# A change to a kernel

A Trainium2 kernel in Tile for eight cores. Each change is traced through the code before it is run; then its result is given, and at the end why.

## The inputs

From the reference program:

~~~python
kernel_name = 'mk_adaln_attn_ffn_d1_seqx_r8_fb44ea'
~~~

The reference program's inputs, by name, type and shape, before any split over the cores:

~~~text
x: bfloat16 [64, 32, 512]
cond_128: bfloat16 [64, 128]
fside_S_0: bfloat16 [32]
L0_cond_W0: bfloat16 [128, 128]
L0_cond_b0: bfloat16 [128]
L0_cond_W1: bfloat16 [128, 128]
L0_cond_b1: bfloat16 [128]
L0_cond_W2: bfloat16 [128, 8]
L0_cond_b2: bfloat16 [8]
L0_cond_weight: bfloat16 [8, 32, 32, 1]
L0_cond_bias_k: bfloat16 [8, 32]
L0_attn_Wq: bfloat16 [512, 512]
L0_attn_Wkv: bfloat16 [512, 32]
L0_attn_Wo: bfloat16 [512, 512]
L0_cond2_weight: bfloat16 [32, 8, 9]
L0_cond2_c_weight: bfloat16 [32, 128]
L0_ffn_W_org: bfloat16 [512, 512]
L0_ffn_lora_down: bfloat16 [8, 512, 64]
L0_ffn_lora_up: bfloat16 [8, 64, 512]
L0_ffn_lora_keys: bfloat16 [8, 128]
L0_ffn_Wq: bfloat16 [128, 512]
~~~

## The kernel

This version passes the check below.

~~~python
import ml_dtypes
import numpy as np
import concourse.bass as bass
from concourse import mybir
from concourse.libnrt import PhysicalAddress, logical_to_physical_core_id
from concourse.replica_groups import get_dma_mask_from_physical
BF = mybir.dt.bfloat16
FP = mybir.dt.float32
HF = mybir.dt.float16
ACTF = mybir.ActivationFunctionType
ALU = mybir.AluOpType
AX = mybir.AxisListType
ET = mybir.EngineType
def input_shard_spec():
    return {
        "x": (("core_a", "core_b", "hbm"), None, None),
        "cond_128": (("core_a", "core_b", "hbm"), None),
    }
def _const_tables():
    p = np.arange(128)
    a = np.zeros((128, 270), np.float32)
    a[:, 0:128] = np.eye(128)
    a[:, 128:132] = (p[:, None] // 32) == np.arange(4)[None, :]
    a[:, 132:136] = 0.25 * (((p[:, None] // 16) % 4) == np.arange(4)[None, :])
    a[:, 136:140] = ((p[:, None] % 32) // 8) == np.arange(4)[None, :]
    a[:, 140:142] = ((p[:, None] // 32) % 2) == np.arange(2)[None, :]
    a[:, 142:270] = (p[:, None] % 32) == (p[None, :] % 32)
    sel = np.zeros((8, 256), np.float32)
    for t in range(2):
        sel[:, 128 * t:128 + 128 * t] = np.arange(8)[:, None] == (4 * t + p[None, :] // 32)
    slopes = np.array([(2.0 ** (-0.25)) ** (i + 1) for i in range(32)], np.float32)
    q = np.arange(32)
    rel = (q[None, :] - q[:, None]).astype(np.float32)
    bias = slopes[None, :, None] * rel[:, None, :]
    bias = np.where((q[None, :] <= q[:, None])[:, None, :], bias, -1e30)
    hi = bias.astype(ml_dtypes.bfloat16)
    lo = np.where(bias > -1e29, bias - hi.astype(np.float32), 0.0)
    b = np.zeros((128, 512), np.float32)
    for j in range(2):
        hs = [8 * n + 4 * j + i for n in (0, 2, 1, 3) for i in range(4)]
        b[64 * j:64 * j + 32] = hi.astype(np.float32)[:, hs].reshape(32, 512)
        b[64 * j + 32:64 * j + 64] = lo[:, hs].reshape(32, 512)
    def split3(z):
        r = []
        for _ in range(3):
            w = z.astype(ml_dtypes.bfloat16).astype(np.float32)
            r.append(w)
            z = z - w
        return np.stack(r)
    c = np.zeros((70, 1152), np.float32)
    for gq in range(8):
        h = 8 * (0, 2, 1, 3)[gq % 4] + 4 * (gq // 4) + p // 32
        k = p % 32
        sl = slice(128 * gq, 128 * gq + 128)
        c[0:16, sl] = np.arange(16)[:, None] == (4 * (gq % 4) + p // 32)[None, :]
        c[32:64, sl] = q[:, None] == k[None, :]
        c[64:67, sl] = split3((slopes[h] * k).astype(np.float32))
        c[67:70, sl] = split3(-slopes[h])
    c[32:64, 1024:] = np.where(q[:, None] > (p % 32)[None, :], -1e30, 0.0)
    c[64:67, 1024:] = 1.0
    c[67:70, 1024:] = (p % 32)[None, :]
    return tuple(z.astype(ml_dtypes.bfloat16) for z in (a, b, sel, c))
def kernel(tc, ins, outs):
    nc = tc.nc
    v, s, g, t_, y_ = nc.vector, nc.scalar, nc.gpsimd, nc.tensor, nc.sync
    out = outs[0]
    ta, tb, ts, tl = _const_tables()
    ca_d = nc.inline_tensor(ta, name="const_a")
    cs_d = nc.inline_tensor(ts, name="const_s")
    cb_d = nc.inline_tensor(tb, name="const_b")
    cl_d = nc.inline_tensor(tl, name="const_l")
    with (
        tc.tile_pool(name="sb", bufs=1) as sb,
        tc.tile_pool(name="psum", bufs=1, space=bass.MemoryType.PSUM) as pp,
    ):
        def sbt(name, shape, dt=BF):
            return sb.tile(shape, dt, name=name, tag=name)
        def ps(t, shape=(128, 512), dt=FP):
            return pp.tile(list(shape), dt, name=f"w{t}", tag=f"w{t}", bufs=2)
        def ps2(t):
            return pp.tile([128, 512], FP, name=f"S{t}", tag=f"S{t}", bufs=2)
        def bc(ap, dim, n):
            a = ap.unsqueeze(dim)
            sh = list(a.shape)
            sh[dim] = n
            return a.broadcast_to(sh)
        recv = [[sbt(f"recv{k}{d}", [128, 4, 256]) for d in range(2)] for k in range(4)]
        osb = [sbt(f"osb{k}", [128, 256]) for k in range(4)]
        condT, cond = sbt("condT", [128, 8]), sbt("cond", [8, 128])
        W0, W1b, W2b = sbt("W0", [128, 128]), sbt("W1b", [128, 128]), sbt("W2b", [128, 8])
        W2, fs = sbt("W2", [128, 8], FP), sbt("fs", [32, 1])
        b0, b1, b2 = sbt("b0", [1, 128]), sbt("b1", [1, 128]), sbt("b2", [1, 8])
        ca, cb, csel = sbt("ca", [128, 270]), sbt("cb", [128, 512]), sbt("csel", [8, 256])
        cl = sbt("cl", [70, 1152])
        p32, p32c = sbt("p32", [32, 8, 33]), sbt("p32c", [32, 200])
        x = [sbt(f"x{t}", [128, 512]) for t in range(2)]
        Wq, Wkv, Wo = sbt("Wq", [128, 4, 512]), sbt("Wkv", [128, 4, 32]), sbt("Wo", [128, 4, 512])
        Worg, down, up = sbt("Worg", [128, 4, 512]), sbt("down", [128, 8, 4, 64]), sbt("up", [128, 4, 512])
        Wqf, keys = sbt("Wqf", [128, 512]), sbt("keys", [8, 128])
        ones = sbt("ones", [128, 128])
        xp = [sbt(f"xp{t}", [128, 520]) for t in range(2)]
        ysr = [sbt(f"ysr{t}", [128, 4, 4, 32]) for t in range(2)]
        xr = ins["x"].rearrange("(t b) s h -> t (b s) h", t=2)
        dum = sbt("dum", [128, 1], FP)
        v.memset(dum[:], 0.0)
        v.memset(ones[:], 1.0)
        s.activation(dum[:], dum[:], ACTF.Gelu)
        y_.dma_start(out=condT[:], in_=ins["cond_128"].rearrange("b d -> d b"))
        y_.dma_start(out=W0[:], in_=ins["L0_cond_W0"][:, :])
        y_.dma_start(out=b0[:], in_=ins["L0_cond_b0"][:].unsqueeze(0))
        y_.dma_start(out=W1b[:], in_=ins["L0_cond_W1"][:, :])
        y_.dma_start(out=b1[:], in_=ins["L0_cond_b1"][:].unsqueeze(0))
        y_.dma_start(out=p32[:, :, 0:32], in_=ins["L0_cond_weight"].rearrange("k o i one -> o k (i one)"))
        y_.dma_start(out=ca[:], in_=ca_d[:, :])
        y_.dma_start(out=x[0][:], in_=xr[0])
        y_.dma_start(out=Wkv[:], in_=ins["L0_attn_Wkv"].rearrange("(c p) n -> p c n", p=128))
        y_.dma_start(out=x[1][:], in_=xr[1])
        y_.dma_start(out=cb[:], in_=cb_d[:, :])
        y_.dma_start(out=Wq[:], in_=ins["L0_attn_Wq"].rearrange("(c p) n -> p c n", p=128))
        y_.dma_start(out=cl[:], in_=cl_d[:, :])
        y_.dma_start(out=Worg[:], in_=ins["L0_ffn_W_org"].rearrange("(c p) n -> p c n", p=128))
        wor = ins["L0_attn_Wo"].rearrange("(n m e) o -> n e m o", n=2, m=4)
        for n in range(2):
            y_.dma_start(out=Wo[64 * n:64 * n + 64], in_=wor[n])
        y_.dma_start(out=down[:].rearrange("p e c r -> p e (c r)"),
                     in_=ins["L0_ffn_lora_down"].rearrange("e (p c) r -> p e (c r)", c=4))
        y_.dma_start(out=Wqf[:], in_=ins["L0_ffn_Wq"][:, :])
        y_.dma_start(out=up[:], in_=ins["L0_ffn_lora_up"].rearrange("(ch e) r o -> (e r) ch o", e=2))
        g.dma_start(out=W2b[:], in_=ins["L0_cond_W2"][:, :])
        g.dma_start(out=p32[:, :, 32], in_=ins["L0_cond_bias_k"].rearrange("k o -> o k"))
        g.dma_start(out=b2[:], in_=ins["L0_cond_b2"][:].unsqueeze(0))
        g.dma_start(out=csel[:], in_=cs_d[:, :])
        g.dma_start(out=p32c[:, 0:72], in_=ins["L0_cond2_weight"].rearrange("o i t -> o (i t)"))
        g.dma_start(out=p32c[:, 72:200], in_=ins["L0_cond2_c_weight"][:, :])
        g.dma_start(out=fs[:], in_=ins["fside_S_0"][:].unsqueeze(1))
        g.dma_start(out=cond[:], in_=ins["cond_128"][:, :])
        ident = ca[:, 0:128]
        m4, m8, mg, m2 = ca[:, 128:132], ca[:, 132:136], ca[:, 136:140], ca[:, 140:142]
        ind = ca[:, 142:270]
        with (
            tc.collective(replica_groups=[list(range(8))], shared_outs=[r[:] for k in recv for r in k], sems=8) as cc,
            tc.manual_schedule(engines={ET.PE, ET.Activation, ET.DVE, ET.Pool}),
        ):
            warm = ps2(1)
            def spin(n):
                for _ in range(n):
                    t_.matmul(warm[:, 0:128], lhsT=ones[:], rhs=ones[:], start=True, stop=True)
            spin(20)
            p1 = ps(0)
            t_.matmul(p1[:, 0:8], lhsT=W0[:], rhs=condT[:], start=True, stop=False)
            t_.matmul(p1[:, 0:8], lhsT=b0[:], rhs=ones[0:1, 0:8], start=False, stop=True)
            h1, h1h, h1l = sbt("h1", [128, 8], FP), sbt("h1h", [128, 8]), sbt("h1l", [128, 8])
            s.activation(h1h[:], p1[:, 0:8], ACTF.Gelu)
            s.activation(h1[:], p1[:, 0:8], ACTF.Gelu)
            v.tensor_tensor(h1l[:], h1[:], h1h[:], ALU.subtract)
            spin(6)
            p2 = ps(1)
            t_.matmul(p2[:, 0:8], lhsT=b1[:], rhs=ones[0:1, 0:8], start=True, stop=False)
            t_.matmul(p2[:, 0:8], lhsT=W1b[:], rhs=h1h[:], start=False, stop=False)
            t_.matmul(p2[:, 0:8], lhsT=W1b[:], rhs=h1l[:], start=False, stop=True)
            h2 = sbt("h2", [128, 8], FP)
            s.activation(h2[:], p2[:, 0:8], ACTF.Gelu)
            s.activation(dum[:], p2[:, 0:1], ACTF.Exp, scale=0.0)
            v.tensor_copy(W2[:], W2b[:])
            spin(4)
            p3 = ps(0)
            t_.matmul(p3[0:8, 0:8], lhsT=h2[:], rhs=W2[:], start=True, stop=False)
            spin(3)
            t_.matmul(p3[0:8, 0:8], lhsT=ones[0:1, 0:8], rhs=b2[:], start=False, stop=True)
            spin(2)
            prep = ps(1)
            t_.matmul(prep[:, 0:264], lhsT=ind[0:32], rhs=p32[:].rearrange("p k i -> p (k i)"), start=True, stop=True)
            lm = sbt("lm", [8, 1], FP)
            v.tensor_reduce(lm[:], p3[0:8, 0:8], AX.X, ALU.max, negate=True)
            spin(5)
            att16, ls, lr16 = sbt("att16", [8, 8], HF), sbt("ls", [8, 1], FP), sbt("lr16", [8, 1], HF)
            s.activation(att16[:], p3[0:8, 0:8], ACTF.Exp, bias=lm[:], accum_out=ls[:])
            prm = sbt("prm", [128, 8, 33])
            v.tensor_copy(prm[:].rearrange("p k i -> p (k i)"), prep[:, 0:264])
            with nc.allow_low_precision("softmax denominators in fp16, like the weights they scale"):
                v.reciprocal(lr16[:], ls[:])
            patt = ps(0)
            for t in range(2):
                t_.matmul(patt[:, 8 * t:8 * t + 8], lhsT=csel[:, 128 * t:128 * t + 128], rhs=att16[:],
                          start=True, stop=True)
            plr = ps(1)
            for t in range(2):
                t_.matmul(plr[:, t:t + 1], lhsT=csel[:, 128 * t:128 * t + 128], rhs=lr16[:],
                          start=True, stop=True)
            spin(6)
            pm = ps(1)
            t_.matmul(pm[:, 0:200], lhsT=ind[0:32], rhs=p32c[:], start=True, stop=True)
            prm2 = sbt("prm2", [128, 200])
            s.copy(prm2[:], pm[:, 0:200])
            spin(10)
            aggT, dagb = [], []
            attc = sbt("attc", [128, 18], FP)
            lrs = attc[:, 16:18]
            E = sbt("convE", [128, 9, 4, 8])
            wv = prm2[:, 0:72].rearrange("p (i t) -> p t i", i=8)
            m4r = sbt("m4r", [128, 2, 4], FP)
            for t in range(2):
                tmp = sbt(f"aggtmp{t}", [128, 8, 33], FP)
                if t == 0:
                    v.tensor_tensor(tmp[:], prm[:], bc(patt[:, 0:8], 2, 33), ALU.mult)
                    v.tensor_copy(attc[:, 0:16], patt[:, 0:16])
                    v.tensor_copy(lrs, plr[:, 0:2])
                else:
                    g.tensor_tensor(tmp[:], prm[:], bc(attc[:, 8:16], 2, 33), ALU.mult)
                    g.tensor_tensor(E[:], bc(wv, 2, 4), bc(bc(mg, 1, 9), 3, 8), ALU.mult)
                agg = sbt(f"agg{t}", [128, 33], FP)
                v.tensor_reduce(agg[:], tmp[:].rearrange("p k i -> p i k"), AX.X, ALU.add)
                if t == 0:
                    v.tensor_tensor(m4r[:], bc(m4, 1, 2), bc(lrs, 2, 4), ALU.mult)
                agt = sbt(f"agt{t}", [128, 32], FP)
                v.transpose(agt[:], agg[:, 0:32])
                ags = sbt(f"ags{t}", [128, 1], FP)
                v.tensor_tensor(ags[:], agg[:, 32:33], lrs[:, t:t + 1], ALU.mult)
                ab = sbt(f"aggT{t}", [128, 4, 32], HF)
                v.tensor_tensor(ab[:], bc(agt[:], 1, 4), bc(m4r[:, t, :], 2, 32), ALU.mult)
                aggT.append(ab)
                db = sbt(f"dagb{t}", [128, 128], HF)
                s.activation(db[:], ident, ACTF.Copy, scale=ags[:])
                dagb.append(db)
            WkR = sbt("WkR", [128, 4, 128])
            for c in range(4):
                g.tensor_copy(WkR[:, c, :].rearrange("p (h d) -> p h d", h=8), bc(Wkv[:, c, 0:16], 1, 8))
            Rm = [[sbt(f"Rm{t}{j}", [70, 128]) for j in range(2)] for t in range(2)]
            Vb = [sbt(f"Vb{t}", [128, 4, 68]) for t in range(2)]
            ETr, Wc = sbt("convET", [128, 9, 32]), sbt("Wc", [128, 9, 66])
            wsum = sbt("wsum", [128, 9], FP)
            g.dma_start(out=keys[:], in_=ins["L0_ffn_lora_keys"][:, :])
            for t in range(2):
                g.tensor_copy(Vb[t][:, :, 64:68], bc(m4, 1, 4))
                g.memset(xp[t][:, 0:4], 0.0)
                g.memset(xp[t][:, 516:520], 0.0)
            for t in range(2):
                for j in range(2):
                    g.tensor_copy(Rm[t][j][:], cl[:, 1024:1152])
            S = [None, None]
            st = [dict(), dict()]
            def stage_sb(t):
                S[t] = [ps2(t), ps2(t)]
                for hf in range(2):
                    t_.matmul(S[t][hf][:], lhsT=ind[64 * hf:64 * hf + 64],
                              rhs=cb[64 * hf:64 * hf + 64], start=True, stop=True, skip_group_check=True)
            def stage_a(t):
                cT = sbt(f"cT{t}", [128, 4, 128], HF)
                for j in range(2):
                    pcT = ps(t)
                    for k in range(2):
                        c = 2 * j + k
                        t_.matmul(pcT[:, 128 * k:128 * k + 128], lhsT=x[t][:, c * 128:(c + 1) * 128],
                                  rhs=aggT[t][:].rearrange("p b o -> p (b o)"),
                                  start=(k == 0), stop=True, skip_group_check=True)
                    t_.matmul(pcT[:, 0:256].rearrange("p (c n) -> p c n", c=2), lhsT=ones[:], rhs=bc(dagb[t][:], 1, 2),
                              start=False, stop=True, skip_group_check=True)
                    (s.copy, v.tensor_copy)[j](cT[:, 2 * j:2 * j + 2].rearrange("p c n -> p (c n)"), pcT[:, 0:256])
                st[t]["cT"] = cT
            def stage_kv(t):
                cT = st[t]["cT"]
                pkv = (ps2, ps)[t](1)
                for c in range(4):
                    t_.matmul(pkv[:, 0:128], lhsT=WkR[:, c, :], rhs=cT[:, c, :],
                              start=(c == 0), stop=(c == 3))
                for c in range(4):
                    t_.matmul(pkv[:, 128:144], lhsT=cT[:, c, :], rhs=Wkv[:, c, 16:32], start=(c == 0), stop=(c == 3))
                Kb = sbt(f"Kb{t}", [128, 4, 4, 32], HF)
                Vp = sbt(f"Vp{t}", [128, 16], HF)
                Ve = sbt(f"Ve{t}", [128, 4, 16], HF)
                v.tensor_tensor(Kb[:], bc(pkv[:, 0:128].rearrange("p (b k) -> p b k", b=4), 2, 4),
                                bc(bc(m8, 1, 4), 3, 32), ALU.mult)
                v.tensor_copy(Vp[:], pkv[:, 128:144])
                g.tensor_tensor(Ve[:], bc(Vp[:], 1, 4), bc(m4, 2, 16), ALU.mult)
                st[t].update(Ve=Ve, Kb=Kb)
            def stage_q(t, j):
                cT = st[t]["cT"]
                if j == 0:
                    st[t]["qT"] = sbt(f"qT{t}", [128, 4, 128], HF)
                pq, qT = ps(t), st[t]["qT"]
                for i in range(2):
                    n = j + 2 * i
                    for c in range(4):
                        t_.matmul(pq[:, i * 128:(i + 1) * 128], lhsT=Wq[:, c, n * 128:(n + 1) * 128],
                                  rhs=cT[:, c, :], start=(c == 0), stop=(c == 3))
                s.copy(qT[:, 2 * j:2 * j + 2].rearrange("p c n -> p (c n)"), pq[:, 0:256])
            def stage_v():
                pv = ps(1)
                Vr = sbt("Vr", [128, 2, 4, 16], HF)
                for t in range(2):
                    t_.matmul(pv[:, 64 * t:64 * t + 64], lhsT=ind, rhs=st[t]["Ve"][:].rearrange("p b d -> p (b d)"),
                              start=True, stop=True)
                s.copy(Vr[:].rearrange("p t b d -> p (t b d)"), pv[:, 0:128])
                for t in range(2):
                    g.tensor_tensor(Vb[t][:, :, 0:64].rearrange("p b (h d) -> p b h d", h=4), bc(Vr[:, t], 2, 4),
                                    bc(bc(m4, 1, 4), 3, 16), ALU.mult)
            def stage_s(t):
                qT, Kb = st[t]["qT"], st[t]["Kb"]
                for n in range(4):
                    for hf in range(2):
                        for b in range(4):
                            t_.matmul(S[t][hf][32 * b:32 * b + 32, n * 128:n * 128 + 128],
                                      lhsT=qT[64 * hf:64 * hf + 64, n, 32 * b:32 * b + 32],
                                      rhs=Kb[64 * hf:64 * hf + 64, b].rearrange("p h k -> p (h k)"),
                                      start=False, stop=True, skip_group_check=True)
            def stage_stq(t):
                qT, Kb = st[t]["qT"], st[t]["Kb"]
                ST = [ps(t), ps(t)]
                for b in range(4):
                    for j in range(2):
                        t_.matmul(ST[j][:].rearrange("p (n q) -> p n q", n=4)[:, :, 32 * b:32 * b + 32],
                                  lhsT=Kb[64 * j:64 * j + 64, b].rearrange("p h k -> p (h k)"),
                                  rhs=qT[64 * j:64 * j + 64, :, 32 * b:32 * b + 32],
                                  start=(b == 0), stop=True, skip_group_check=True)
                st[t]["ST"] = ST
                st[t]["AT"] = [sbt(f"AT{t}{j}", [128, 4, 128]) for j in range(2)]
            def stage_max(t, j):
                mx = sbt(f"mx{t}{j}", [128, 16])
                s3 = S[t][j][:].rearrange("p (h k) -> p h k", h=16)
                with nc.allow_low_precision("row max rounded to bf16"):
                    v.tensor_reduce(mx[:], s3, AX.X, ALU.max, negate=True)
                st[t][f"mx{j}"] = mx
            def stage_mt(t, j):
                mx = st[t][f"mx{j}"]
                pm = S[t][j][:, 0:64].bitcast(BF)
                t_.transpose(pm[0:16, 0:128], mx[:], ident)
                s.copy(Rm[t][j][0:16, :], pm[0:16, 0:128])
            def stage_ep(t, j):
                ST = st[t]["ST"][j]
                for k in range(4):
                    gq = 4 * j + k
                    t_.matmul(ST[:, 128 * k:128 * k + 128], lhsT=cl[:, 128 * gq:128 * gq + 128], rhs=Rm[t][j][:],
                              start=False, stop=True, skip_group_check=True)
            def stage_ea(t, j):
                s.activation(st[t]["AT"][j][:].rearrange("p g n -> p (g n)"), st[t]["ST"][j][:], ACTF.Exp)
            def stage_av(t, j):
                AT = st[t]["AT"][j]
                if j == 0:
                    st[t]["pO"] = [None, None]
                    st[t]["oT"] = sbt(f"oT{t}", [128, 4, 128])
                pO = st[t]["pO"][j] = ps2(t)
                for k in range(4):
                    for b in range(4):
                        t_.matmul(pO[32 * b:32 * b + 32, 68 * k:68 * k + 68],
                                  lhsT=AT[:, k, 32 * b:32 * b + 32], rhs=Vb[t][:, b, :],
                                  start=True, stop=True, skip_group_check=True)
            def stage_n(t, j):
                po = st[t]["pO"][j][:, 0:272].rearrange("p (g n) -> p g n", g=4)
                rD = sbt(f"rD{t}{j}", [128, 4, 4], FP)
                v.reciprocal(rD[:], po[:, :, 64:68])
                on = sbt(f"on{t}{j}", [128, 256])
                v.tensor_tensor(on[:].rearrange("p (g h d) -> p g h d", g=4, h=4),
                                po[:, :, 0:64].rearrange("p g (h d) -> p g h d", h=4), bc(rD[:], 3, 16), ALU.mult)
                st[t][f"on{j}"] = on
            def stage_ot(t, j):
                on, oT = st[t][f"on{j}"], st[t]["oT"]
                pt = ps(1, (128, 1024), BF)
                for k in range(2):
                    t_.transpose(pt[:, 128 * k:128 * k + 128], on[:, 128 * k:128 * k + 128], ident)
                s.copy(oT[:, j::2], pt[:, 0:256].rearrange("p (c n) -> p c n", c=2))
            def stage_o(t):
                oT = st[t]["oT"]
                px = ps2(t)
                for c in (0, 2, 1, 3):
                    t_.matmul(px[:], lhsT=oT[:, c, :], rhs=Wo[:, c, :], start=(c == 0), stop=(c == 3))
                v.tensor_tensor(xp[t][:, 4:516], px[:], x[t][:], ALU.add)
            def stage_conv(t):
                yT = sbt(f"yT{t}", [128, 4, 128])
                py = [ps2(t), ps2(t)]
                for c in range(4):
                    for tt in range(-1, 9):
                        for r in range(2):
                            rs = slice(64 * r, 64 * r + 64)
                            o = py[r][:, 66 * c:66 * c + 66]
                            if tt < 0:
                                t_.matmul(o, lhsT=ones[rs, :], rhs=dctx[t][rs, :], start=True, stop=False)
                            else:
                                t_.matmul(o, lhsT=xp[t][rs, c + tt:c + tt + 509:4], rhs=Wc[rs, tt, :],
                                          start=False, stop=(tt == 8))
                for r in range(2):
                    pv = py[r][:, 0:264].rearrange("p (c n) -> p c n", c=4)
                    s.copy(ysr[t][:, :, 2 * r:2 * r + 2, 0], pv[:, :, 64:66])
                    s.copy(yT[:, :, 64 * r:64 * r + 64], pv[:, :, 0:64])
                st[t]["yT"] = yT
            def stage_pc(t):
                co = st[t]["co"]
                pC = ps(t)
                for c in range(4):
                    t_.matmul(pC[:, 4 * c:4 * c + 4], lhsT=co[:, 2 * c:2 * c + 2, :].rearrange("p e r -> p (e r)"),
                              rhs=ident[:, 0:128:32], start=True, stop=True)
                Cc = sbt(f"Cc{t}", [128, 16], FP)
                v.tensor_copy(Cc[:], pC[:, 0:16])
                st[t]["Cc"] = Cc
            def stage_router(t):
                pl = ps(t)
                for c in range(4):
                    t_.matmul(pl[:, 0:8], lhsT=ysr[t][:, c].rearrange("p b o -> p (b o)"), rhs=G[:, c, :],
                              start=(c == 0), stop=(c == 3))
                st[t]["pl"] = pl
            def stage_rs(t):
                pl = st[t]["pl"]
                rm = sbt(f"rm{t}", [128, 1], FP)
                v.tensor_reduce(rm[:], pl[:, 0:8], AX.X, ALU.max, negate=True)
                re = sbt(f"re{t}", [128, 8], FP)
                rsum = sbt(f"rsum{t}", [128, 1], FP)
                s.activation(re[:], pl[:, 0:8], ACTF.Exp, bias=rm[:], accum_out=rsum[:])
                rr = sbt(f"rr{t}", [128, 1], FP)
                v.reciprocal(rr[:], rsum[:])
                st[t].update(re=re, rr=rr)
            def stage_co(t):
                re, rr = st[t]["re"], st[t]["rr"]
                co = sbt(f"co{t}", [128, 8, 64])
                v.tensor_scalar(co[:], bc(re[:], 2, 64), rr[:], None, ALU.mult)
                st[t]["co"] = co
            def stage_h(t):
                yT = st[t]["yT"]
                ph = ps(t)
                for n in range(4):
                    for c in range(4):
                        t_.matmul(ph[:, n * 128:(n + 1) * 128],
                                  lhsT=downc[:, c, n * 128:(n + 1) * 128], rhs=yT[:, c, :],
                                  start=(c == 0), stop=(c == 3))
                st[t]["ph"] = ph
            def stage_hs(t):
                ph, Cc = st[t]["ph"], st[t]["Cc"]
                hs = sbt(f"hs{t}", [128, 4, 128])
                v.tensor_tensor(hs[:].rearrange("p c (b n) -> p (c b) n", b=4),
                                ph[:].rearrange("p (cb n) -> p cb n", n=32), bc(Cc[:], 2, 32), ALU.mult)
                st[t]["hs"] = hs
            def stage_base(t):
                yT = st[t]["yT"]
                po = [ps2(t), ps2(t)]
                for c in range(4):
                    for k in range(2):
                        t_.matmul(po[k][:, 0:256], lhsT=yT[:, c, :], rhs=WoT[:, c, 256 * k:256 * k + 256],
                                  start=(c == 0), stop=(c == 3))
                st[t]["po"] = po
            def stage_add(t, k):
                v.tensor_tensor(osb[2 * t + k][:], st[t]["po"][k][:, 0:256],
                                xp[t][:, 4 + 256 * k:260 + 256 * k], ALU.add)
            def stage_out(t):
                po, hs = st[t]["po"], st[t]["hs"]
                for k in range(2):
                    cs_ = slice(256 * k, 256 * k + 256)
                    for c in range(4):
                        t_.matmul(po[k][:, 0:256], lhsT=hs[:, c, :], rhs=up[:, c, cs_],
                                  start=False, stop=True, skip_group_check=True)
            def send(pieces, first):
                for arm in tc.SwitchCoreId([ET.Pool], n=128):
                    r = arm.logical % 8
                    root = logical_to_physical_core_id(arm.logical - r, arm.pa.node_id)
                    rpa = PhysicalAddress.from_phys(root)
                    for k in pieces:
                        if r != 0:
                            cc.remote_dma(recv[k][r // 4][:, r % 4], osb[k][:], pid=rpa.pnc, routing_id=rpa.rid,
                                          dma_engine_mask=get_dma_mask_from_physical(arm.pa.phys, root),
                                          remote_sem=cc.sems[2 * k + r // 4])
                        else:
                            if first and k == pieces[0]:
                                cc.wait_entry_barrier(synchronizes=[])
                            for d in range(2):
                                tot = sum(
                                    bin(get_dma_mask_from_physical(
                                        logical_to_physical_core_id(arm.logical + q, arm.pa.node_id),
                                        arm.pa.phys)).count("1")
                                    for q in range(4 * d + (d == 0), 4 * d + 4))
                                cc.wait_inc(cc.sems[2 * k + d], tot, acquire=[recv[k][d][:]])
            cj = [sbt(f"cj{t}", [128, 128], FP) for t in range(2)]
            dctx = [sbt(f"dctx{t}", [128, 66]) for t in range(2)]
            cs = [sbt(f"cs{t}", [128, 1], FP) for t in range(2)]
            def prep_conv_b():
                v.transpose(ETr[:].rearrange("p t o -> p (t o)"), E[:].rearrange("p t a b -> p (t a b)"))
            def prep_conv_c():
                v.tensor_reduce(wsum[:], ETr[:], AX.X, ALU.add)
                g.tensor_tensor(Wc[:, :, 0:64].rearrange("p t (b o) -> p t b o", b=2), bc(ETr[:], 2, 2),
                                bc(bc(m2, 1, 9), 3, 32), ALU.mult)
                g.tensor_tensor(Wc[:, :, 64:66], bc(wsum[:], 2, 2), bc(m2, 1, 9), ALU.mult)
            def prep_ctx_a():
                pr = ps2(1)
                crep = sbt("crep", [128, 257])
                t_.matmul(pr[:, 256:257], lhsT=ind[0:32], rhs=fs[:], start=True, stop=True)
                for t in range(2):
                    t_.matmul(pr[:, 128 * t:128 * t + 128], lhsT=csel[:, 128 * t:128 * t + 128], rhs=cond[:],
                              start=True, stop=True)
                s.copy(crep[:], pr[:, 0:257])
                st[0]["fb"] = crep[:, 256:257]
                for t in range(2):
                    g.tensor_tensor(cj[t][:], crep[:, 128 * t:128 * t + 128], prm2[:, 72:200], ALU.mult)
            def prep_ctx(t):
                v.tensor_reduce(cs[t][:], cj[t][:], AX.X, ALU.add)
            def prep_dctx(t):
                g.tensor_tensor(cs[t][:], cs[t][:], st[0]["fb"], ALU.add)
                for r in range(2):
                    rs = slice(64 * r, 64 * r + 64)
                    g.tensor_scalar(dctx[t][rs, 0:64], ident[rs, rs], cs[t][rs], None, ALU.mult)
                g.tensor_scalar(dctx[t][:, 64:66], m2, cs[t][:], None, ALU.mult)
            G = sbt("G", [128, 4, 8])
            def prep_router(t):
                pk = ps(t)
                t_.matmul(pk[:, 0:8], lhsT=keys[:], rhs=ident[0:8, 0:8], start=True, stop=True)
                kT = sbt("kT", [128, 8])
                s.copy(kT[:], pk[:, 0:8])
                for c in range(4):
                    t_.matmul(pk[:, 64 + 8 * c:72 + 8 * c], lhsT=Wqf[:, c::4], rhs=kT[:], start=True, stop=True)
                s.activation(G[:].rearrange("p c e -> p (c e)"), pk[:, 64:96], ACTF.Copy,
                             scale=float(1.0 / (32.0 * np.sqrt(128.0))))
            WoT = sbt("WoT", [128, 4, 512])
            downc = sbt("downc", [128, 4, 512])
            def prep_wot_t(k):
                pw = st[0][f"pw{k}"] = ps(0, (128, 1024), BF)
                for i in range(2):
                    for oc in range(4):
                        t_.transpose(pw[:, i * 512 + oc * 128:i * 512 + (oc + 1) * 128], Worg[:, oc, 2 * k + i::4], ident)
            def prep_wot_e(k, i, eng):
                eng(WoT[:, 2 * k + i, :], st[0][f"pw{k}"][:, 512 * i:512 * i + 512])
            stage_a(0)
            stage_sb(0)
            prep_conv_b()
            stage_a(1)
            stage_kv(0)
            prep_conv_c()
            stage_q(0, 0)
            stage_q(0, 1)
            stage_kv(1)
            for t in range(2):
                g.memset(ysr[t][:], 0.0)
            stage_q(1, 0)
            stage_s(0)
            stage_q(1, 1)
            stage_max(0, 0)
            stage_max(0, 1)
            prep_ctx_a()
            stage_v()
            stage_sb(1)
            stage_mt(0, 0)
            stage_stq(0)
            stage_s(1)
            stage_mt(0, 1)
            stage_ep(0, 0)
            stage_max(1, 0)
            stage_max(1, 1)
            stage_ea(0, 0)
            stage_ep(0, 1)
            stage_stq(1)
            stage_mt(1, 0)
            stage_ea(0, 1)
            stage_ep(1, 0)
            stage_av(0, 0)
            stage_mt(1, 1)
            prep_wot_t(0)
            stage_ea(1, 0)
            stage_ep(1, 1)
            stage_n(0, 0)
            stage_av(0, 1)
            prep_wot_t(1)
            stage_ea(1, 1)
            stage_n(0, 1)
            stage_ot(0, 0)
            stage_av(1, 0)
            stage_n(1, 0)
            stage_ot(0, 1)
            stage_av(1, 1)
            stage_n(1, 1)
            for t in range(2):
                prep_ctx(t)
            prep_dctx(0)
            stage_o(0)
            stage_ot(1, 0)
            stage_ot(1, 1)
            for c in range(4):
                g.tensor_copy(downc[:, c, :].rearrange("p (e r) -> p e r", e=8), down[:, :, c, :])
            prep_dctx(1)
            prep_wot_e(0, 0, s.copy)
            prep_wot_e(0, 1, s.copy)
            stage_o(1)
            prep_wot_e(1, 0, s.copy)
            prep_wot_e(1, 1, s.copy)
            stage_conv(0)
            prep_router(0)
            stage_conv(1)
            stage_router(0)
            stage_rs(0)
            stage_co(0)
            stage_h(0)
            stage_pc(0)
            stage_base(0)
            stage_hs(0)
            stage_router(1)
            stage_rs(1)
            stage_out(0)
            stage_add(0, 0)
            stage_co(1)
            stage_add(0, 1)
            send([0, 1], True)
            stage_h(1)
            stage_pc(1)
            stage_base(1)
            stage_hs(1)
            stage_out(1)
            stage_add(1, 0)
            stage_add(1, 1)
            send([2, 3], False)
        o4 = out.rearrange("(r t b) s h -> t (b s) r h", r=8, t=2)
        for arm in tc.SwitchCoreId([ET.SP], n=128):
            if arm.logical % 8 == 0:
                for k in range(4):
                    t, lo_ = k // 2, 256 * (k % 2)
                    hi_ = lo_ + 256
                    y_.dma_start(out=o4[t][:, 0, lo_:hi_], in_=osb[k][:])
                    y_.dma_start(out=o4[t][:, 1:4, lo_:hi_], in_=recv[k][0][:, 1:4])
                    y_.dma_start(out=o4[t][:, 4:8, lo_:hi_], in_=recv[k][1][:])
~~~

## The check

Each version is built for the chip and then run in the instruction-level simulator with its race detector on. The run must end, and the outputs must be finite and agree with the reference within bounds. A version can fail by a data race, a semaphore race, a deadlock, NaN or inf, wrong values, a read of memory that it has not written, or a refusal by the build. The simulator fills memory that was never written with NaN and refuses most reads of bytes that still belong to an earlier tile. Tile gives a tile its slot at its first write; tiles of one tag take their slots in the order in which the code first writes them, while other ready work may be reordered; a deadlock over slots is found when the kernel is built.

## Change 1, to the kernel above

~~~diff
--- before.py
+++ after.py
@@ -192,7 +192,7 @@
             t_.matmul(pm[:, 0:200], lhsT=ind[0:32], rhs=p32c[:], start=True, stop=True)
             prm2 = sbt("prm2", [128, 200])
             s.copy(prm2[:], pm[:, 0:200])
-            spin(10)
+            spin(8)
             aggT, dagb = [], []
             attc = sbt("attc", [128, 18], FP)
             lrs = attc[:, 16:18]
@@ -259,7 +259,7 @@
                 st[t]["cT"] = cT
             def stage_kv(t):
                 cT = st[t]["cT"]
-                pkv = (ps2, ps)[t](1)
+                pkv = ps2(1)
                 for c in range(4):
                     t_.matmul(pkv[:, 0:128], lhsT=WkR[:, c, :], rhs=cT[:, c, :],
                               start=(c == 0), stop=(c == 3))
@@ -324,7 +324,7 @@
                 mx = st[t][f"mx{j}"]
                 pm = S[t][j][:, 0:64].bitcast(BF)
                 t_.transpose(pm[0:16, 0:128], mx[:], ident)
-                s.copy(Rm[t][j][0:16, :], pm[0:16, 0:128])
+                (s.copy, v.tensor_copy)[t](Rm[t][j][0:16, :], pm[0:16, 0:128])
             def stage_ep(t, j):
                 ST = st[t]["ST"][j]
                 for k in range(4):
@@ -364,10 +364,11 @@
                 for c in (0, 2, 1, 3):
                     t_.matmul(px[:], lhsT=oT[:, c, :], rhs=Wo[:, c, :], start=(c == 0), stop=(c == 3))
                 v.tensor_tensor(xp[t][:, 4:516], px[:], x[t][:], ALU.add)
-            def stage_conv(t):
-                yT = sbt(f"yT{t}", [128, 4, 128])
-                py = [ps2(t), ps2(t)]
-                for c in range(4):
+            def stage_conv(t, cs_):
+                if cs_[0] == 0:
+                    st[t].update(yT=sbt(f"yT{t}", [128, 4, 128]), py=[ps2(t), ps2(t)])
+                yT, py = st[t]["yT"], st[t]["py"]
+                for c in cs_:
                     for tt in range(-1, 9):
                         for r in range(2):
                             rs = slice(64 * r, 64 * r + 64)
@@ -377,11 +378,10 @@
                             else:
                                 t_.matmul(o, lhsT=xp[t][rs, c + tt:c + tt + 509:4], rhs=Wc[rs, tt, :],
                                           start=False, stop=(tt == 8))
-                for r in range(2):
+                for r in range(2 if cs_[-1] == 3 else 0):
                     pv = py[r][:, 0:264].rearrange("p (c n) -> p c n", c=4)
                     s.copy(ysr[t][:, :, 2 * r:2 * r + 2, 0], pv[:, :, 64:66])
                     s.copy(yT[:, :, 64 * r:64 * r + 64], pv[:, :, 0:64])
-                st[t]["yT"] = yT
             def stage_pc(t):
                 co = st[t]["co"]
                 pC = ps(t)
@@ -472,6 +472,7 @@
                 v.transpose(ETr[:].rearrange("p t o -> p (t o)"), E[:].rearrange("p t a b -> p (t a b)"))
             def prep_conv_c():
                 v.tensor_reduce(wsum[:], ETr[:], AX.X, ALU.add)
+            def prep_conv_d():
                 g.tensor_tensor(Wc[:, :, 0:64].rearrange("p t (b o) -> p t b o", b=2), bc(ETr[:], 2, 2),
                                 bc(bc(m2, 1, 9), 3, 32), ALU.mult)
                 g.tensor_tensor(Wc[:, :, 64:66], bc(wsum[:], 2, 2), bc(m2, 1, 9), ALU.mult)
@@ -495,22 +496,25 @@
                     g.tensor_scalar(dctx[t][rs, 0:64], ident[rs, rs], cs[t][rs], None, ALU.mult)
                 g.tensor_scalar(dctx[t][:, 64:66], m2, cs[t][:], None, ALU.mult)
             G = sbt("G", [128, 4, 8])
-            def prep_router(t):
-                pk = ps(t)
+            kT = sbt("kT", [128, 8])
+            def prep_router_a():
+                pk = ps(1)
                 t_.matmul(pk[:, 0:8], lhsT=keys[:], rhs=ident[0:8, 0:8], start=True, stop=True)
-                kT = sbt("kT", [128, 8])
                 s.copy(kT[:], pk[:, 0:8])
+            def prep_router_b():
+                pk = ps(1)
                 for c in range(4):
-                    t_.matmul(pk[:, 64 + 8 * c:72 + 8 * c], lhsT=Wqf[:, c::4], rhs=kT[:], start=True, stop=True)
-                s.activation(G[:].rearrange("p c e -> p (c e)"), pk[:, 64:96], ACTF.Copy,
+                    t_.matmul(pk[:, 8 * c:8 * c + 8], lhsT=Wqf[:, c::4], rhs=kT[:], start=True, stop=True)
+                s.activation(G[:].rearrange("p c e -> p (c e)"), pk[:, 0:32], ACTF.Copy,
                              scale=float(1.0 / (32.0 * np.sqrt(128.0))))
             WoT = sbt("WoT", [128, 4, 512])
             downc = sbt("downc", [128, 4, 512])
-            def prep_wot_t(k):
-                pw = st[0][f"pw{k}"] = ps(0, (128, 1024), BF)
-                for i in range(2):
-                    for oc in range(4):
-                        t_.transpose(pw[:, i * 512 + oc * 128:i * 512 + (oc + 1) * 128], Worg[:, oc, 2 * k + i::4], ident)
+            def prep_wot_t(k, i):
+                if i == 0:
+                    st[0][f"pw{k}"] = ps(0, (128, 1024), BF)
+                pw = st[0][f"pw{k}"]
+                for oc in range(4):
+                    t_.transpose(pw[:, i * 512 + oc * 128:i * 512 + (oc + 1) * 128], Worg[:, oc, 2 * k + i::4], ident)
             def prep_wot_e(k, i, eng):
                 eng(WoT[:, 2 * k + i, :], st[0][f"pw{k}"][:, 512 * i:512 * i + 512])
             stage_a(0)
@@ -522,74 +526,79 @@
             stage_q(0, 0)
             stage_q(0, 1)
             stage_kv(1)
-            for t in range(2):
-                g.memset(ysr[t][:], 0.0)
             stage_q(1, 0)
             stage_s(0)
+            stage_stq(0)
             stage_q(1, 1)
+            prep_conv_d()
+            for t in range(2):
+                g.memset(ysr[t][:], 0.0)
+            stage_v()
             stage_max(0, 0)
             stage_max(0, 1)
+            stage_sb(1)
+            stage_s(1)
+            stage_mt(0, 0)
             prep_ctx_a()
-            stage_v()
-            stage_sb(1)
-            stage_mt(0, 0)
-            stage_stq(0)
-            stage_s(1)
+            stage_max(1, 0)
+            stage_max(1, 1)
+            for t in range(2):
+                prep_ctx(t)
             stage_mt(0, 1)
             stage_ep(0, 0)
-            stage_max(1, 0)
-            stage_max(1, 1)
             stage_ea(0, 0)
             stage_ep(0, 1)
+            stage_ea(0, 1)
             stage_stq(1)
             stage_mt(1, 0)
-            stage_ea(0, 1)
+            stage_mt(1, 1)
+            stage_av(0, 0)
             stage_ep(1, 0)
-            stage_av(0, 0)
-            stage_mt(1, 1)
-            prep_wot_t(0)
             stage_ea(1, 0)
             stage_ep(1, 1)
+            stage_ea(1, 1)
             stage_n(0, 0)
             stage_av(0, 1)
-            prep_wot_t(1)
-            stage_ea(1, 1)
+            prep_wot_t(0, 0)
             stage_n(0, 1)
+            stage_av(1, 0)
+            prep_wot_t(0, 1)
             stage_ot(0, 0)
-            stage_av(1, 0)
             stage_n(1, 0)
+            stage_av(1, 1)
+            prep_wot_t(1, 0)
             stage_ot(0, 1)
-            stage_av(1, 1)
             stage_n(1, 1)
-            for t in range(2):
-                prep_ctx(t)
-            prep_dctx(0)
+            prep_wot_t(1, 1)
+            stage_ot(1, 0)
             stage_o(0)
-            stage_ot(1, 0)
             stage_ot(1, 1)
+            prep_router_a()
+            for t in range(2):
+                prep_dctx(t)
             for c in range(4):
                 g.tensor_copy(downc[:, c, :].rearrange("p (e r) -> p e r", e=8), down[:, :, c, :])
-            prep_dctx(1)
             prep_wot_e(0, 0, s.copy)
+            stage_o(1)
+            prep_router_b()
             prep_wot_e(0, 1, s.copy)
-            stage_o(1)
             prep_wot_e(1, 0, s.copy)
+            stage_conv(0, (0, 1, 2, 3))
             prep_wot_e(1, 1, s.copy)
-            stage_conv(0)
-            prep_router(0)
-            stage_conv(1)
+            stage_conv(1, (0, 1))
             stage_router(0)
             stage_rs(0)
             stage_co(0)
+            stage_conv(1, (2, 3))
             stage_h(0)
             stage_pc(0)
+            stage_router(1)
             stage_base(0)
             stage_hs(0)
-            stage_router(1)
             stage_rs(1)
+            stage_co(1)
             stage_out(0)
             stage_add(0, 0)
-            stage_co(1)
             stage_add(0, 1)
             send([0, 1], True)
             stage_h(1)
~~~

### Trace

1. The hunks in order.
- `spin(10)` becomes `spin(8)`: fewer writes to `warm`, tag S1.
- `stage_kv`: `pkv = ps2(1)` for both t, so `stage_kv(1)` moves from tag w1 to S1.
- `stage_mt`: for t=1 the copy into `Rm[1][j]` goes to Vector.
- `stage_conv(t, cs_)`: takes a chunk tuple; yT and py live in `st[t]`; the copies run only when `cs_[-1] == 3`.
- `prep_conv_c` is split; the Pool half becomes `prep_conv_d`.
- `prep_router` is split into `_a` and `_b`, tag w1 instead of w0; kT is created outside.
- `prep_wot_t(k, i)`: half a pw tile per call, tag w0.
- The call list is reordered: `stage_stq(0)`, `stage_v`, `stage_sb(1)`, `stage_s(1)`, `prep_ctx_a`, the `prep_ctx` calls, and the tail around conv(1).

2. Budget. `ps` and `ps2` give tags w0, w1, S0 and S1 with `bufs=2` each, one 2 KiB bank per tile: 4 × 2 = 8 banks, all of PSUM. Every tag therefore has exactly two slots and none to spare. The body runs under `tc.manual_schedule(engines={ET.PE, ET.Activation, ET.DVE, ET.Pool})`, so the written order of calls is taken as the order on those four engines.

3. `spin(8)`: `warm` takes an S1 slot at the first `spin(20)`, and its last write is in this spin. Nothing reads it. Its slot is free before `stage_a(0)`. No harm here.

4. `pkv = ps2(1)` twice. The S1 sequence begins warm, pkv0, pkv1. With warm in slot 0, pkv0 takes slot 1, and pkv1 needs warm or pkv0 released; step 3 gives the first. The readers of each are `v.tensor_tensor(Kb[:], ...)` and `v.tensor_copy(Vp[:], pkv[:, 128:144])`, issued in the same stage. Each bank holds two groups one after the other, with `start=(c == 0)`; the first group is complete when the second starts, and only bits, not data, are cleared. This closes.

5. `stage_stq(0)` right after `stage_s(0)`: two w0 tiles, ST00 and ST01. The w0 tiles before them are the pq tiles of q(0,0) and q(0,1), both read by `s.copy(qT[...])` earlier. Inputs qT0 and Kb0 are ready. ST00 and ST01 stay until `stage_ea(0,0)` and `stage_ea(0,1)`; is w0 asked for between? q(1,1) and `stage_v` use w1. The next w0 tile is pw0, after both ea calls. Clean.

6. `stage_v` earlier: pv is w1, after q(1,0) and q(1,1), whose copies precede it. Both Ve tiles are Pool writes in kv(0) and kv(1), earlier on that queue. The `prep_conv_d` inputs, ETr and wsum, come from Vector work already issued in `prep_conv_b` and `prep_conv_c`. Satisfied.

7. `stage_sb(1)` and `stage_s(1)` now precede `prep_ctx_a`. `S[t] = [ps2(t), ps2(t)]` with t=1 takes S1 tiles four and five, S10 and S11. pkv0 and pkv1 have been read, so both slots are granted. From here both S1 slots are occupied. When do they come free? The accessors are `stage_s(1)` (PE), `stage_max(1,j)` (Vector), and `stage_mt(1,j)`, where `pm = S[t][j][:, 0:64].bitcast(BF)` is written by `t_.transpose` and read by `v.tensor_copy` into Rm. The release of S10 needs the copy of mt(1,0); that of S11 needs the copy of mt(1,1).

8. Now `prep_ctx_a`. Its body is untouched by the diff: `pr = ps2(1)`, first written by `t_.matmul(pr[:, 256:257], ...)`. It is the sixth S1 tile. The new call order reads `stage_sb(1)`, `stage_s(1)`, `stage_mt(0, 0)`, `prep_ctx_a()`, `stage_max(1, 0)`, `stage_max(1, 1)`, `prep_ctx` twice, `stage_mt(0, 1)`, ..., `stage_stq(1)`, `stage_mt(1, 0)`, `stage_mt(1, 1)`. At pr's first write S10 and S11 hold both slots.

9. Can the slot be freed while PE stands at that matmul? S10 needs the transpose of mt(1,0), which is later on PE, behind `stage_mt(0,1)`, `stage_ep(0,0)`, `stage_ep(0,1)` and `stage_stq(1)`. So pr's matmul waits for a release that depends on a later instruction of the same queue. A second cycle closes through Vector: `prep_ctx(t)` reads cj, which Pool computes from crep, which `s.copy(crep[:], pr[:, 0:257])` fills; the Vector copy in mt(1,0) is written behind that `prep_ctx`. Both loops run through pr.

10. Does the old order show the same? There `prep_ctx_a()` stood before `stage_sb(1)`: S1 held only pkv0 and warm, both dead, so pr was granted; S10 and S11 then followed after one copy of pr. The inversion is new. Could pr's matmul slip past mt(1,1)? Only if the scheduler may reorder within PE and Vector, which `manual_schedule` over those engines speaks against.

11. Remaining places. The `stage_mt` Vector copy reads bf16 from PSUM, which the Trainium skill's page "PSUM — Partial Sum Buffer" allows for any dtype, and it writes SBUF. The bias rows of Rm come from Pool copies long before. pw0 and pw1 hold w0 until `prep_wot_e`, and the router tiles moved to w1, so w0 is next asked for by `stage_router(0)`, after `prep_wot_e(1, 1, s.copy)`. kT is written in `_a` and read in `_b`. `G` is written before `stage_router(0)`.

12. `stage_conv(1,(0,1))` then `(2,3)`: the first call creates yT and py, since `cs_[0] == 0`. The second runs c=2 and 3, then the copies, since `cs_[-1] == 3`. Router(0) between them uses w0, another bank. `stage_router(1)` and `stage_h(1)` read ysr1 and yT1 only after the second call. Sound.

13. Weighing: the only fault found is the slot cycle of steps 7 to 9: three simultaneous claims on the two S1 slots, with the third written on PE ahead of the instructions that free the first two. It holds for every timing in the written order and meets the slot allocation at build time, before any value is computed. The forecast is a deadlock over the S1 slots at `pr`.

Verdict before the run: it deadlocks (chance of passing: 4 in 100).

### Result

The version deadlocked.

~~~text
concourse.bass_interp.DeadlockException: Deadlock detected!
Tile S1_538 (needed by I-540, InstMatmult from kernel.py::482) is waiting for a slot of tag 'S1' (without tag= or offset=, a tile's tag is its name) of pool 'psum' (bufs=2); all of that tag's slots are held by S1_500, S1_501.
If the tiles on a line above must be live at the same time, raise bufs= for their tag or give some of them another tag.
Core 0, ins I-541, InstMatmult from kernel.py::484 deadlocked waiting for instruction I-540, InstMatmult from kernel.py::482 to start in instruction I-541
Core 0, ins I-542, InstMatmult from kernel.py::484 deadlocked waiting for instruction I-540, InstMatmult from kernel.py::482 to start in instruction I-542
Core 0, ins I-542, InstMatmult from kernel.py::484 deadlocked waiting for instruction I-541, InstMatmult from kernel.py::484 to start in instruction I-542
Core 0, ins I-543, InstTensorCopy from kernel.py::486 deadlocked waiting for instruction I-540, InstMatmult from kernel.py::482 to complete in instruction I-543
Core 0, ins I-543, InstTensorCopy from kernel.py::486 deadlocked waiting for instruction I-542, InstMatmult from kernel.py::484 to complete in instruction I-543
Core 0, ins I-543, InstTensorCopy from kernel.py::486 deadlocked waiting for instruction I-541, InstMatmult from kernel.py::484 to complete in instruction I-543
Core 0, ins I-544, InstTensorTensor from kernel.py::489 deadlocked waiting for instruction I-543, InstTensorCopy from kernel.py::486 to complete in instruction I-544
Core 0, ins I-545, InstTensorTensor from kernel.py::489 deadlocked waiting for instruction I-543, InstTensorCopy from kernel.py::486 to complete in instruction I-545
Core 0, ins I-545, InstTensorTensor from kernel.py::489 deadlocked waiting for instruction I-544, InstTensorTensor from kernel.py::489 to start in instruction I-545
Core 0, ins I-550, InstTensorReduce from kernel.py::491 deadlocked waiting for instruction I-544, InstTen
~~~

## Trying a fix

Steps 7 to 9 found it: `S1_538` is `pr`, asked for by I-540, and `S1_500` and `S1_501` are `S10` and `S11`, held until `stage_mt(1, j)`. The message is cut at I-550. `prep_ctx_a()` must precede `stage_sb(1)`; the other moves can stay.

~~~diff
--- before.py
+++ after.py
@@ -537,8 +537,8 @@
             stage_max(0, 0)
             stage_max(0, 1)
+            prep_ctx_a()
             stage_sb(1)
             stage_s(1)
             stage_mt(0, 0)
-            prep_ctx_a()
             stage_max(1, 0)
             stage_max(1, 1)
~~~

S1 now runs warm, pkv0, pkv1, `pr`, `S10`, `S11`. `pr` needs only pkv0 read, and `S11` needs only the earlier-written copy into `crep`. Later S1 tiles, and the w0, w1 and S0 sequences, also find two-slot room, each release written before the next claim. The remaining risk is a fault hidden by the deadlock in the split convolution or the moved router tiles; none shows in their order. Chance of passing: 93 in 100.

The patched version passed the check.

The run confirms that moving `prep_ctx_a()` ahead of `stage_sb(1)` cures the deadlock; the patched version was not run on a chip. "must precede" is too strong: `pr` as a `w1` tile at the place change 1 gave it would also break the loop, by the code. Given up is the placement of these matmuls behind `stage_s(1)`, and `S11` now waits for the `crep` copy. The other hunks passed together; none was tested alone.

## Why change 1 failed

A tile's first write waits for a slot of its tag, and under the written order of `tc.manual_schedule` an access that must precede the slot's release can neither stand later on the waiting engine nor depend on work that does. The rule comes from the code and the message. Before the change, `prep_ctx_a()` stood ahead of `stage_sb(1)`, when tag `S1` held only dead tiles.

On a chip. The build stops while the instructions are being ordered, so no program exists and nothing reaches a chip.

The trace in hindsight. Steps 7 to 9 decided it, and they hold. Step 10 leaned on how `manual_schedule` orders PE and Vector, which is not printed; the message agrees with the written order, since I-540 found no slot and I-545 waits for I-544 to start although neither reads what the other writes. The clean verdicts in steps 5, 6, 11 and 12 are supported by the patched version, which passed and keeps those lines. The second loop through Vector in step 9 agrees with the message's chain as far as it is printed.

To carry over. When a call that takes a tile is moved past calls that take all the slots of its tag under a manual schedule, list that tag's tiles in first-write order and check that at least one holder can be released while the new first write waits: none of its accesses may stand behind that write on its engine, or wait through another engine for work that does.
